# Finer interleaving of vector work in the top-p diffusion search, and a four-slot, two-pass weight split in the filter stage

A Trainium2 kernel in raw Bass, reviewed for correctness before it was run.

## The reference

~~~python
import numpy as np
import jax
import jax.numpy as jnp
def _softmax(x, axis=-1):
    return jax.nn.softmax(x, axis=axis)
def _gelu(x):
    return jax.nn.gelu(x, approximate=True)
def _silu(x):
    return jax.nn.silu(x)
def _sigmoid(x):
    return jax.nn.sigmoid(x)
def _layernorm(x, axis=-1, eps=1e-5):
    m = jnp.mean(x, axis=axis, keepdims=True)
    v = jnp.var(x, axis=axis, keepdims=True)
    return (x - m) / jnp.sqrt(v + eps)
def _scatter_add(tgt, idx, src, axis=0):
    return tgt.at[idx].add(src)
def _segment_sum(src, seg, n):
    return jax.ops.segment_sum(src, seg, n)
kernel_name = 'mk_adj_preln_d4_adj_256_8a90e8'
def setup_inputs(seed: int = 0):
    np.random.seed(seed)
    _w = jnp.asarray
    def _rec_inputs():
        import jax
        import jax.numpy as jnp
        _gk = jax.random.key(seed)
        x = -0.0005207 + 1.001 * jax.random.normal(jax.random.fold_in(_gk, 1), (2708, 256), jnp.float32)
        _a = jax.random.bernoulli(jax.random.fold_in(_gk, 2), 0.00590842, (2708, 2708))
        _a = jnp.logical_or(_a, jnp.swapaxes(_a, -1, -2))
        _a = jnp.logical_or(_a, jnp.eye(2708, dtype=bool))
        _af = _a.astype(jnp.float32)
        adj = _af
        return x, adj
    x, adj = _rec_inputs()
    def _L0_gnn_setup():
        import jax, jax.numpy as jnp
        import numpy as np
        NEG_INF = -9000000000000000.0
        ALPHA = 0.2
        key = jax.random.key(seed)
        ks = jax.random.split(key, 8)
        N, F = (8192, 256)
        h = jax.random.normal(ks[0], (N, F), dtype=jnp.float32)
        adj = jax.random.randint(ks[1], (N, N), 0, 2).astype(jnp.float32)
        W = jax.random.normal(ks[2], (F, F), dtype=jnp.float32) * 0.05
        a = jax.random.normal(ks[3], (2 * F, 1), dtype=jnp.float32) * 0.05
        w_ih = jax.random.normal(ks[4], (3 * F, F), dtype=jnp.float32) * 0.05
        w_hh = jax.random.normal(ks[5], (3 * F, F), dtype=jnp.float32) * 0.05
        b_ih = jax.random.normal(ks[6], (3 * F,), dtype=jnp.float32) * 0.05
        b_hh = jax.random.normal(ks[7], (3 * F,), dtype=jnp.float32) * 0.05
        return {'h': h, 'adj': adj, 'W': W, 'a': a, 'w_ih': w_ih, 'w_hh': w_hh, 'b_ih': b_ih, 'b_hh': b_hh}
    _L0_gnn_all = _L0_gnn_setup()
    _L0_gnn_in = {k: v for k, v in _L0_gnn_all.items() if k in ('W', 'a', 'w_ih', 'w_hh', 'b_ih', 'b_hh', )}
    del _L0_gnn_all
    def _L1_gnn_setup():
        import jax, jax.numpy as jnp
        import numpy as np
        N = 8192
        D_IN = 256
        D_OUT = 256
        key = jax.random.key(seed)
        k1, k2, k3 = jax.random.split(key, 3)
        input = jax.random.normal(k1, (N, D_IN), dtype=jnp.float32)
        adjacencyMatrix = jax.random.uniform(k2, (N, N), dtype=jnp.float32)
        W = jax.random.normal(k3, (D_OUT, D_IN), dtype=jnp.float32) * (1.0 / np.sqrt(D_IN))
        return {'input': input, 'adjacencyMatrix': adjacencyMatrix, 'W': W}
    _L1_gnn_all = _L1_gnn_setup()
    _L1_gnn_in = {k: v for k, v in _L1_gnn_all.items() if k in ('W', )}
    del _L1_gnn_all
    def _L2_gnn_setup():
        import jax, jax.numpy as jnp
        import numpy as np
        D_IN = 256
        D_ATTN = 64
        STEPS = 2
        TOP_P = 0.9
        TAU = 1.0
        LN_EPS = 1e-05
        N_NODES = 8192
        def _top_p_attention(X, W1, W2, W3):
            q = X @ W1.T @ W2.T
            k = X @ W3.T
            logits = q @ k.T / TAU
            probs = jax.nn.softmax(logits, axis=-1)
            idx = jnp.argsort(-probs, axis=-1)
            sp = jnp.take_along_axis(probs, idx, axis=-1)
            cs = jnp.cumsum(sp, axis=-1)
            keep_sorted = cs - sp < TOP_P
            rows = jnp.arange(probs.shape[0])[:, None]
            mask = jnp.zeros(probs.shape, dtype=bool).at[rows, idx].set(keep_sorted)
            A = probs * mask
            return A / jnp.maximum(A.sum(-1, keepdims=True), 1e-12)
        key = jax.random.key(seed)
        ks = jax.random.split(key, 8)
        N, d, da, steps = (N_NODES, D_IN, D_ATTN, STEPS)
        X = jax.random.normal(ks[0], (N, d), dtype=jnp.float32)
        S = jax.random.uniform(ks[1], (N, N), dtype=jnp.float32)
        W1 = jax.random.normal(ks[2], (da, d), dtype=jnp.float32) / np.sqrt(d)
        W2 = jax.random.normal(ks[3], (da, da), dtype=jnp.float32) / np.sqrt(da)
        W3 = jax.random.normal(ks[4], (da, d), dtype=jnp.float32) / np.sqrt(d)
        U1 = jax.random.normal(ks[5], (steps, d, d), dtype=jnp.float32) / np.sqrt(d)
        U2 = jax.random.normal(ks[6], (steps, d, d), dtype=jnp.float32) / np.sqrt(d)
        ln_g = jnp.ones((d,), dtype=jnp.float32)
        ln_b = jnp.zeros((d,), dtype=jnp.float32)
        return {'X': X, 'S': S, 'W1': W1, 'W2': W2, 'W3': W3, 'U1': U1, 'U2': U2, 'ln_g': ln_g, 'ln_b': ln_b}
    _L2_gnn_all = _L2_gnn_setup()
    _L2_gnn_in = {k: v for k, v in _L2_gnn_all.items() if k in ('W1', 'W2', 'W3', 'U1', 'U2', 'ln_g', 'ln_b', )}
    del _L2_gnn_all
    def _L3_gnn_setup():
        import jax, jax.numpy as jnp
        import numpy as np
        N = 20000
        D = 256
        F = 256
        K = F // 8
        key = jax.random.key(seed)
        k1, k2, k3, k4, k5 = jax.random.split(key, 5)
        h = jax.random.normal(k1, (N, D), dtype=jnp.float32)
        adj = jax.random.uniform(k2, (N, N), dtype=jnp.float32)
        W1 = jax.random.normal(k3, (D, K), dtype=jnp.float32) * 0.05
        W2 = jax.random.normal(k4, (K, D, F), dtype=jnp.float32) * 0.05
        b = jax.random.normal(k5, (K, F), dtype=jnp.float32) * 0.05
        return {'h': h, 'adj': adj, 'W1': W1, 'W2': W2, 'b': b}
    _L3_gnn_all = _L3_gnn_setup()
    _L3_gnn_in = {k: v for k, v in _L3_gnn_all.items() if k in ('W1', 'W2', 'b', )}
    del _L3_gnn_all
    return {
        "x": x,
        "adj": adj,
        "L0_gnn_W": _L0_gnn_in["W"],
        "L0_gnn_a": _L0_gnn_in["a"],
        "L0_gnn_w_ih": _L0_gnn_in["w_ih"],
        "L0_gnn_w_hh": _L0_gnn_in["w_hh"],
        "L0_gnn_b_ih": _L0_gnn_in["b_ih"],
        "L0_gnn_b_hh": _L0_gnn_in["b_hh"],
        "L1_gnn_W": _L1_gnn_in["W"],
        "L2_gnn_W1": _L2_gnn_in["W1"],
        "L2_gnn_W2": _L2_gnn_in["W2"],
        "L2_gnn_W3": _L2_gnn_in["W3"],
        "L2_gnn_U1": _L2_gnn_in["U1"],
        "L2_gnn_U2": _L2_gnn_in["U2"],
        "L2_gnn_ln_g": _L2_gnn_in["ln_g"],
        "L2_gnn_ln_b": _L2_gnn_in["ln_b"],
        "L3_gnn_W1": _L3_gnn_in["W1"],
        "L3_gnn_W2": _L3_gnn_in["W2"],
        "L3_gnn_b": _L3_gnn_in["b"],
    }
def reference(x, adj, L0_gnn_W, L0_gnn_a, L0_gnn_w_ih, L0_gnn_w_hh, L0_gnn_b_ih, L0_gnn_b_hh, L1_gnn_W, L2_gnn_W1, L2_gnn_W2, L2_gnn_W3, L2_gnn_U1, L2_gnn_U2, L2_gnn_ln_g, L2_gnn_ln_b, L3_gnn_W1, L3_gnn_W2, L3_gnn_b):
    import jax
    import jax.numpy as jnp
    def _L0_gnn_ref(h, adj, W, a, w_ih, w_hh, b_ih, b_hh):
        import jax, jax.numpy as jnp
        import numpy as np
        NEG_INF = -9000000000000000.0
        ALPHA = 0.2
        F_out = W.shape[1]
        Wh = h @ W
        src = Wh @ a[:F_out]
        dst = Wh @ a[F_out:]
        e = jax.nn.leaky_relu(src + dst.T, ALPHA)
        att = jnp.where(adj > 0, e, NEG_INF)
        att = jax.nn.softmax(att, axis=1)
        h_prime = att @ Wh
        gi = h_prime @ w_ih.T + b_ih
        gh = h @ w_hh.T + b_hh
        i_r, i_z, i_n = jnp.split(gi, 3, axis=1)
        h_r, h_z, h_n = jnp.split(gh, 3, axis=1)
        r = jax.nn.sigmoid(i_r + h_r)
        z = jax.nn.sigmoid(i_z + h_z)
        n = jnp.tanh(i_n + r * h_n)
        return (1.0 - z) * n + z * h
    def _L1_gnn_ref(input, adjacencyMatrix, W):
        import jax, jax.numpy as jnp
        import numpy as np
        N = 8192
        D_IN = 256
        D_OUT = 256
        d_inv_sqrt = jnp.sum(adjacencyMatrix, axis=1) ** (-0.5)
        A_norm = adjacencyMatrix * d_inv_sqrt[:, None] * d_inv_sqrt[None, :]
        h = A_norm @ input
        return h @ W.T
    def _L2_gnn_ref(X, S, W1, W2, W3, U1, U2, ln_g, ln_b):
        import jax, jax.numpy as jnp
        import numpy as np
        D_IN = 256
        D_ATTN = 64
        STEPS = 2
        TOP_P = 0.9
        TAU = 1.0
        LN_EPS = 1e-05
        N_NODES = 8192
        def _top_p_attention(X, W1, W2, W3):
            q = X @ W1.T @ W2.T
            k = X @ W3.T
            logits = q @ k.T / TAU
            probs = jax.nn.softmax(logits, axis=-1)
            idx = jnp.argsort(-probs, axis=-1)
            sp = jnp.take_along_axis(probs, idx, axis=-1)
            cs = jnp.cumsum(sp, axis=-1)
            keep_sorted = cs - sp < TOP_P
            rows = jnp.arange(probs.shape[0])[:, None]
            mask = jnp.zeros(probs.shape, dtype=bool).at[rows, idx].set(keep_sorted)
            A = probs * mask
            return A / jnp.maximum(A.sum(-1, keepdims=True), 1e-12)
        N = X.shape[0]
        R = S + jnp.eye(N, dtype=X.dtype)
        R = R / R.sum(-1, keepdims=True)
        Z = jnp.zeros_like(X)
        Xf = X
        Xa = X
        for n in range(STEPS):
            A = _top_p_attention(Xa, W1, W2, W3)
            Xf = R @ Xf
            Xa = A @ Xa
            Z = Z + Xf @ U1[n].T + Xa @ U2[n].T
        h = X + Z
        mu = h.mean(-1, keepdims=True)
        var = jnp.mean((h - mu) ** 2, axis=-1, keepdims=True)
        return (h - mu) / jnp.sqrt(var + LN_EPS) * ln_g + ln_b
    def _L3_gnn_ref(h, adj, W1, W2, b):
        import jax, jax.numpy as jnp
        import numpy as np
        N = 20000
        D = 256
        F = 256
        K = F // 8
        node = h @ W1
        hw = jnp.einsum('nc,kcf->nkf', h, W2)
        x = jnp.einsum('nk,nkf->nf', node, hw)
        x = adj @ x
        x = x + node @ b
        return jax.nn.relu(x)
    h = jnp.maximum(_layernorm(x, axis=-1), 0.0)
    x = x + _L0_gnn_ref(h, adj, L0_gnn_W, L0_gnn_a, L0_gnn_w_ih, L0_gnn_w_hh, L0_gnn_b_ih, L0_gnn_b_hh)
    h = jnp.maximum(_layernorm(x, axis=-1), 0.0)
    x = x + _L1_gnn_ref(h, adj, L1_gnn_W)
    h = jnp.maximum(_layernorm(x, axis=-1), 0.0)
    x = x + _L2_gnn_ref(h, adj, L2_gnn_W1, L2_gnn_W2, L2_gnn_W3, L2_gnn_U1, L2_gnn_U2, L2_gnn_ln_g, L2_gnn_ln_b)
    h = jnp.maximum(_layernorm(x, axis=-1), 0.0)
    x = x + _L3_gnn_ref(h, adj, L3_gnn_W1, L3_gnn_W2, L3_gnn_b)
    return x
_drawn_inputs = setup_inputs
def setup_inputs(seed=0):
    import zlib
    import numpy as np
    out = dict(_drawn_inputs(seed))
    spreads = {'L2_gnn_ln_g': (1.0, 0.2), 'L2_gnn_ln_b': (0.0, 0.1)}
    factors = {'L0_gnn_a': 6.162, 'L0_gnn_b_hh': 2.715, 'L3_gnn_b': 8.0}
    for name, (base, spread) in spreads.items():
        noise = np.random.default_rng([zlib.crc32(name.encode()), seed]).standard_normal(out[name].shape)
        drawn = base * np.exp(spread * noise) if base else spread * noise
        out[name] = jnp.asarray(drawn.astype(out[name].dtype))
    for name, factor in factors.items():
        out[name] = (out[name] * factor).astype(out[name].dtype)
    return out
~~~

## The kernel before

This version passed the check below.

Parts that the change does not touch are left out, as marked.

~~~python
import concourse.bass as bass
from concourse import mybir
from contextlib import ExitStack
F32 = mybir.dt.float32
F16 = mybir.dt.float16
BF16 = mybir.dt.bfloat16
F8 = mybir.dt.float8e4
I32 = mybir.dt.int32
ALU = mybir.AluOpType
ACT = mybir.ActivationFunctionType
AX = mybir.AxisListType
N, D = 2708, 256
T = -(-N // 128)
NP = T * 128
DA = 64
K3 = 32
BANK = 512
CB = BANK // 128
CHUNKS = [(b, min(CB, T - b)) for b in range(0, T, CB)]
NCH = len(CHUNKS)
LCH = [(c, min(BANK, N - c)) for c in range(0, N, BANK)]
NL = len(LCH)
SH = 1024.0
SP = 8192.0
SX = 8.0
SW = 4096.0
EPS = 1e-5
TOP_P = 0.9
SLOPE = 0.2
LOWEST = 0x38000000
ROUNDING = 2e-6
Z90 = 1.2815516
ACT_ROUNDS = 2
PLAIN, ROUNDS, MORE = 3, 7, 2
BITS = 27
# ... lines 36 to 68 left out
def reuse(eng, sem, t, per=1, buffers=2):
    if not (isinstance(t, int) and t < buffers):
        eng.wait_ge(sem, t * per + (1 - buffers) * per)
def moved(eng, sem, t, k):
    eng.wait_ge(sem[k], t * 8 + (16 - 8 * k))
def reuse_moved(eng, sem, t, k):
# ... lines 75 to 82 left out
class Core:
    def __init__(self, nc, ctx):
        self.nc = nc
        sb = self.sb = lambda name, shape, dt=F32, c=ctx: c.enter_context(nc.sbuf_tensor(name, shape, dt))
# ... lines 87 to 95 left out
        self.bank = [ctx.enter_context(nc.psum_tensor(f"bank{b}", [128, BANK], F32)) for b in range(8)]
        self.fences = {e: ctx.enter_context(nc.semaphore(n)) for n, e in
                       (("act_fence", nc.scalar), ("pe_fence", nc.tensor), ("dve_fence", nc.vector),
                        ("pool_fence", nc.gpsimd))}
    def fence(self, eng):
        eng.sem_inc(self.fences[eng], 1)
def constants(core, x):
    nc = core.nc
    with nc.cleanup_on_exit(), ExitStack() as ctx:
        x_loaded = nc.alloc_semaphore("x_loaded")
        zeroed = nc.alloc_semaphore("zeroed")
# ... lines 107 to 129 left out
def layernorm(core, name, src, relu=True, parts=False, scale_rows=None, affine=None, x_kept=None):
    nc, X, H, HL = core.nc, core.X, core.H, core.HL
    with nc.cleanup_on_exit(), ExitStack() as ctx:
        sem = {k: nc.alloc_semaphore(f"{name}_{k}")
# ... lines 134 to 151 left out
        def _(dve):
# ... lines 153 to 172 left out
            def low(t, k):
                dve.wait_ge(sem["hi_done"], t + 1)
                dve.tensor_tensor(lo(HL, t), u[k][:], hi(HL, t), ALU.subtract).then_inc(sem["lo_done"], 1)
            def scale_and_add(t, k):
                dve.wait_ge(sem["rows_done"], t + 1)
# ... lines 178 to 187 left out
        def _(act):
# ... lines 189 to 191 left out
            def rows(t, k):
                act.activation(cols(H, t), cols(src, t), ACT.Relu if relu else ACT.Identity,
                               bias=cols(nmr, t, 1), scale=cols(rstd, t, 1)).then_inc(sem["rows_done"], 1)
            def high(t, k):
                act.wait_ge(sem["scaled"], t + 1)
                core.fence(act)
                act.activation(hi(HL, t), u[k][:], ACT.Copy).then_inc(sem["hi_done"], 1)
            pipelined(act, [(0, rows), (1, high)] if parts else [(0, rows)])
def load_weight(sp, sem, dst, dram, rows=128):
# ... lines 201 to 214 left out
def attention_features(core, HLw, S, dB, dpB, dmin, W, a):
    nc, HL, idh = core.nc, core.HL, core.idh
    xt_bank, wh_bank = core.bank[0:2], core.bank[2:4]
    with nc.cleanup_on_exit(), ExitStack() as ctx:
        sem = lambda n: nc.alloc_semaphore(f"wh_{n}")
# ... lines 220 to 253 left out
        def _(act):
            def evacuate(t, k):
                reuse(act, wh_ready, t)
                act.wait_ge(xt_ready, t + 1)
                act.activation(xT[k][:], xt_bank[k][:, 0:D], ACT.Copy, scale=1 / SH).then_inc(xT_ready, 1)
            def high(t, k):
                act.wait_ge(wh_ready, t + 1)
                core.fence(act)
                act.activation(hi(HLw, t), wh_bank[k][:, 0:D], ACT.Copy, scale=SH).then_inc(hi_done, 1)
            pipelined(act, [(0, evacuate), (1, high)])
            for n, (b, m) in enumerate(CHUNKS):
                act.wait_ge(stored, n + 1)
                act.activation(dB[:, b * 128:(b + m) * 128], xt_bank[n % 2][:, 0:m * 128],
                               ACT.Copy).then_inc(dB_done, 1)
        @block.vector
        def _(dve):
            dve.wait_ge(loaded, 32)
            def rest(t, k):
                ps = wh_bank[k][:, 0:D]
                reuse(dve, scored, t, 2)
                dve.wait_ge(hi_done, t + 1)
                dve.scalar_tensor_tensor(out=lo(HLw, t), in0=ps, scalar=SH, in1=hi(HLw, t),
                                         op0=ALU.mult, op1=ALU.subtract)
                for e in range(2):
                    dve.scalar_tensor_tensor(out=scr[:, e * D:e * D + D], in0=ps, scalar=1.0, in1=aB[:, e * D:e * D + D],
# ... lines 279 to 281 left out
                dve.tensor_copy(S[:, bass.ds(t, 1)], sd[:, 2 * k:2 * k + 1]).then_inc(scored, 1)
                dve.tensor_copy(dcol[:, bass.ds(t, 1)], sd[:, 2 * k + 1:2 * k + 2]).then_inc(scored, 1)
            pipelined(dve, [(0, rest)])
            dve.wait_ge(scored, 2 * T)
            dve.tensor_copy(rep[:].rearrange("p (t n) -> p t n", t=T),
                            dcol[:].unsqueeze(2).to_broadcast([128, T, 128])).then_inc(rep_ready, 1)
            dve.wait_ge(dB_done, NCH)
            c = Chain(dve, tail)
            c(dve.tensor_reduce(out=dmin[:], in_=dB[:, 0:N], op=ALU.min, axis=AX.X))
            c(dve.tensor_scalar(dmin[:], dmin[:], -1.0, None, ALU.add))
            dve.tensor_scalar(dpB[:], dB[:], dmin[:, 0:1], None, ALU.subtract)
def high_parts(act, bank, PhT, pT_ready, hi_done, t, also=None):
    for n, (b, m) in enumerate(CHUNKS):
        act.wait_ge(pT_ready, t * NCH + n + 1)
        act.activation(PhT[:, b * 128:(b + m) * 128], bank[n % len(bank)][:, 0:m * 128],
                       ACT.Copy, scale=SP).then_inc(hi_done, 1)
        if also:
            also(n, b, m)
def low_parts(dve, bank, PhT, PlT, hi_done, lo_done, t):
    for n, (b, m) in enumerate(CHUNKS):
        dve.wait_ge(hi_done, t * NCH + n + 1)
        dve.scalar_tensor_tensor(out=PlT[:, b * 128:(b + m) * 128], in0=bank[n % len(bank)][:, 0:m * 128],
                                 scalar=SP, in1=PhT[:, b * 128:(b + m) * 128],
                                 op0=ALU.mult, op1=ALU.subtract).then_inc(lo_done, 1)
def transpose_rows(pe, bank, P, idf, lo_done, pT_ready, t, also=None):
    nb = len(bank)
    for n, (b, m) in enumerate(CHUNKS):
        if not (isinstance(t, int) and t * NCH + n < nb):
            pe.wait_ge(lo_done, t * NCH + n + 1 - nb)
        for j in range(m):
            last = pe.transpose(bank[n % nb][:, j * 128:j * 128 + 128],
                                P[:, (b + j) * 128:(b + j) * 128 + 128], idf[:])
        last.then_inc(pT_ready, 1)
        if also:
            also(n, b, m)
def probabilities_times(pe, ps, PhT, PlT, V):
    for j in range(T):
        blk = slice(j * 128, j * 128 + 128)
        vh, vl = V[:, j * 2 * D:j * 2 * D + D], V[:, j * 2 * D + D:j * 2 * D + 2 * D]
        pe.matmul(ps, PhT[:, blk], vh, start=j == 0, stop=False)
        pe.matmul(ps, PhT[:, blk], vl, start=False, stop=False)
        last = pe.matmul(ps, PlT[:, blk], vh, start=False, stop=j == T - 1)
    return last
def adjacency_times(pe, ps, a8, V, start=True):
    for j in range(T):
        for part in range(2):
            last = pe.matmul(ps, a8[:, j * 128:j * 128 + 128],
                             V[:, (2 * j + part) * D:(2 * j + part) * D + D],
                             start=start and j == 0 and part == 0, stop=j == T - 1 and part == 1)
    return last
def gat_gru(core, HLw, S, dpB, dmin, adj, adjT8, w_ih, w_hh, b_ih, b_hh):
    nc, X, H = core.nc, core.X, core.H
    p_bank, (a_bank, pv_bank, xt_bank, rz_bank, n_bank) = core.bank[0:3], core.bank[3:8]
    with nc.cleanup_on_exit(), ExitStack() as ctx:
        sem = lambda n: nc.alloc_semaphore(f"gat_{n}")
# ... lines 337 to 349 left out
        A = [sb(f"A{k}", [128, NP]) for k in range(2)]
        P = [sb(f"P{k}", [128, NP]) for k in range(2)]
# ... lines 352 to 366 left out
        def _(sp):
# ... lines 368 to 375 left out
            def store(t, k):
                sp.wait_ge(a8_done, t * NCH + NCH)
                sp.dma_start(adjT8[bass.ds(t * 128, 128), :], a8[k][:].bitcast(F16)).then_inc(a8_stored[k], 16)
            pipelined(sp, [(0, load), (2, store)])
# ... lines 380 to 386 left out
        def _(dve):
# ... lines 388 to 406 left out
            def probabilities(t, k):
                dve.wait_ge(exp_done, t * 2 + 2)
                dve.tensor_tensor(P[k][:, 0:N], P[k][:, 0:N], E2[:], ALU.max).then_inc(merged, 1)
                dve.wait_ge(merged, t + 1)
                dve.scalar_tensor_tensor(out=P[k][:, 0:N], in0=P[k][:, 0:N], scalar=1.0, in1=A[k][:, 0:N],
                                         op0=ALU.mult, op1=ALU.mult, accum_out=sk(k, 7)).then_inc(p_ready, 1)
            def lows(t, k):
                low_parts(dve, p_bank, PhT[k], PlT[k], hi_done, lo_done, t)
            def take_product(t, k):
# ... lines 416 to 432 left out
            def candidate(t, k):
# ... lines 434 to 437 left out
                dve.scalar_tensor_tensor(out=inn[k][:], in0=hn[k][:], scalar=0.5, in1=inn[k][:],
                                         op0=ALU.mult, op1=ALU.add).then_inc(pre_n, 1)
            def update(t, k):
                dve.wait_ge(n_done, t + 1)
                c = Chain(dve, gru_steps, t * 3)
# ... lines 443 to 451 left out
        def _(act):
            def exps(t, k):
                reuse(act, merged, t, buffers=1)
                act.wait_ge(small, t * 7 + 7)
                act.activation(E2[:], P[k][:, 0:N], ACT.Exp, bias=sk(k, 6), scale=SLOPE).then_inc(exp_done, 1)
                act.activation(P[k][:, 0:N], P[k][:, 0:N], ACT.Exp, bias=sk(k, 5)).then_inc(exp_done, 1)
            def transposed(t, k):
                def adjacency(n, b, m):
                    act.wait_ge(aT_ready, t * NCH + n + 1)
                    core.fence(act)
                    act.activation(a8[k][:, b * 128:(b + m) * 128], a_bank[:, 0:m * 128], ACT.Copy,
# ... lines 463 to 466 left out
            def features(t, k):
                reuse(act, gates_ready, t)
                act.wait_ge(xt_ready, t + 1)
                act.activation(xT[k][:], xt_bank[:], ACT.Copy).then_inc(xT_ready, 1)
            def sigmoids(t, k):
                act.wait_ge(gates_read, t * 3 + 3)
                act.activation(rz[k][:], rz[k][:], ACT.Tanh, scale=0.5).then_inc(rz_done, 1)
            def tanh(t, k):
                act.wait_ge(pre_n, t + 1)
# ... lines 476 to 478 left out
        def _(pe):
            pe.wait_ge(padded, 2)
            pe.wait_ge(loaded, 64)
            def transposes(t, k):
                def adjacency(n, b, m):
                    if not (isinstance(t, int) and t * NCH + n < 1):
                        pe.wait_ge(a8_done, t * NCH + n)
                    for j in range(m):
                        last = pe.transpose(a_bank[:, j * 128:j * 128 + 128],
# ... lines 488 to 491 left out
            def product(t, k):
                reuse(pe, hp_ready, t, 3, buffers=1)
                pe.wait_ge(lo_done, t * NCH + NCH)
                pe.wait_ge(a8_done, t * NCH + NCH)
                core.fence(pe)
                probabilities_times(pe, pv_bank[:, 0:D], PhT[k], PlT[k], HLw)
# ... lines 498 to 517 left out
def degrees(core):
    nc, deg = core.nc, core.deg
    with nc.cleanup_on_exit(), ExitStack() as ctx:
        root_ready, newton, step = (nc.alloc_semaphore(f"deg_{n}") for n in ("root", "newton", "step"))
# ... lines 522 to 532 left out
def gcn(core, adjT8, W):
    nc, X, HL = core.nc, core.X, core.HL
    y_bank, t_bank, o_bank = core.bank[0:2], core.bank[2:4], core.bank[4:6]
    with nc.cleanup_on_exit(), ExitStack() as ctx:
        sem = lambda n: nc.alloc_semaphore(f"gcn_{n}")
# ... lines 538 to 573 left out
        def _(act):
            def evacuate(t, k):
                reuse(act, o_ready, t)
                act.wait_ge(yt_ready, t + 1)
                act.activation(yT[k][:], t_bank[k][:, 0:D], ACT.Copy, scale=1 / SH).then_inc(yT_ready, 1)
            pipelined(act, [(1, evacuate)])
        @block.vector
        def _(dve):
            def scale(t, k):
                reuse(dve, yt_ready, t)
                dve.wait_ge(y_ready, t + 1)
# ... lines 585 to 590 left out
def keys(core, name, src, kT, W3, x_kept=None):
    nc = core.nc
    t_bank, k_bank = core.bank[0:2], core.bank[2:4]
    with nc.cleanup_on_exit(), ExitStack() as ctx:
        sem = lambda n: nc.alloc_semaphore(f"{name}_{n}")
# ... lines 596 to 622 left out
        def _(act):
            def evacuate(t, k):
                reuse(act, k_ready, t)
                act.wait_ge(xt_ready, t + 1)
                act.activation(xT[k][:], t_bank[k][:, 0:D], ACT.Copy, scale=1 / SH).then_inc(xT_ready, 1)
            pipelined(act, [(0, evacuate)])
        @block.vector
# ... lines 630 to 635 left out
def diffusion_step(core, name, srcA, srcF, dstA, dstF, kT, adjT8, W1, W2, U1, U2):
# ... lines 637 to 639 left out
    with nc.cleanup_on_exit(), ExitStack() as ctx:
        sem = lambda n: nc.alloc_semaphore(f"{name}_{n}")
# ... lines 642 to 655 left out
        E = [[sb(f"E{q}{j}", [128, N + 1]) for j in range(2)] for q in range(2)]
        M = [core.X[:, j * NP:(j + 1) * NP] for j in range(2)]
# ... lines 658 to 730 left out
        def _(pe):
            pe.wait_ge(loaded, 64)
            pe.wait_ge(padded, 3)
            def multiply(p, q):
                for j in range(2):
# ... lines 736 to 738 left out
                    reuse(pe, u_added, t, buffers=1)
                    pe.wait_ge(lo_done, t * NCH + NCH)
                    moved(pe, a8_loaded, t, j)
                    core.fence(pe)
# ... lines 743 to 746 left out
                    reuse(pe, vT_ready, t, buffers=1)
                    pe.wait_ge(taken, t * 2 + 2)
                    for i, a in enumerate((va, va, vf, vf)):
                        last = pe.transpose(xt_bank[:, i * 128:i * 128 + 128],
# ... lines 751 to 755 left out
            def logits(p, q):
                for j in range(2):
# ... lines 758 to 769 left out
                    for n, (c, m) in enumerate(LCH):
                        if not (isinstance(t, int) and t * NL + n < 2):
                            pe.wait_ge(l_done, t * NL + n - 1)
                        pe.matmul(l_bank[n % 2][:, 0:m], qT[:], kT[:, c:c + m],
                                  start=True, stop=True).then_inc(l_ready, 1)
            pipelined(pe, [(0, logits), (2, multiply)], T // 2)
        @block.scalar
        def _(act):
# ... lines 778 to 780 left out
            def products(t):
                act.wait_ge(taken, t * 2 + 2)
                if dstA is not None:
                    core.fence(act)
                    act.activation(hi(dstA, t), va[:], ACT.Copy).then_inc(v_hi, 1)
                    act.activation(hi(dstF, t), vf[:], ACT.Copy).then_inc(v_hi, 1)
                act.wait_ge(vt_ready, t + 1)
                act.activation(vT[:], xt_bank[:], ACT.Copy, scale=1 / SH).then_inc(vT_ready, 1)
            def logits(p, q):
                reuse(act, p_ready, p, 2)
                for j in range(2):
                    t = p * 2 + j
                    act.wait_ge(q_ready, t * 3 + 1)
                    act.activation(xT[:], q_bank[:, 0:D], ACT.Copy, scale=1 / SH).then_inc(q_done, 1)
                    act.wait_ge(q_ready, t * 3 + 2)
                    act.activation(q1[:], q_bank[0:DA, 2 * 128:3 * 128], ACT.Copy).then_inc(q_done, 1)
                    act.wait_ge(q_ready, t * 3 + 3)
                    act.activation(qT[:], q_bank[0:DA, 3 * 128:], ACT.Copy).then_inc(q_done, 1)
                    for n, (c, m) in enumerate(LCH):
                        act.wait_ge(l_ready, t * NL + n + 1)
                        act.activation(E[q][j][:, c:c + m], l_bank[n % 2][:, 0:m], ACT.Copy).then_inc(l_done, 1)
            def moments_of(p, q):
                for j in range(2):
                    t = p * 2 + j
                    act.wait_ge(l_done, t * NL + NL)
                    for i, (func, sums) in enumerate(((ACT.Identity, sl), (ACT.Square, sq))):
                        for h in range(2):
# ... lines 808 to 814 left out
            def exponentials(p, q):
                act.wait_ge(top8_done, p * 2 + 2)
                act.activation(of(nm, q), top8[:, 16 * q:16 * q + 16:8], ACT.Copy, scale=-1.0).then_inc(neg_max, 2)
                act.wait_ge(neg_max, p * 2 + 2)
                for j in range(2):
                    e8 = top8[:, 16 * q + 8 * j:16 * q + 8 * j + 8]
                    act.activation(E[q][j][:, 0:N], E[q][j][:, 0:N], ACT.Exp, bias=at(nm, q, j),
                                   accum_out=at(Z, q, j))
                    act.activation(e8, e8, ACT.Exp, bias=at(nm, q, j)).then_inc(exp_done, 1)
            def guess(p, q):
                act.wait_ge(guessed, p * 3 + 3)
                act.activation(of(t0, q), of(t0, q), ACT.Exp).then_inc(exp_done, 1)
                act.activation(of(r0, q), of(r0, q), ACT.Exp, scale=0.5).then_inc(exp_done, 1)
            def sums(p, q, n):
                if n == 0:
                    act.wait_ge(exp_done, p * 4 + 4)
                    act.wait_ge(moments, p * 8 + 8)
                else:
                    act.wait_ge(begun, p + 1)
                core.fence(act)
                for j in range(2):
                    t = at(t0, q, j) if n == 0 else state[q][n][:, j:j + 1]
                    for i, (func, a) in enumerate(((ACT.Relu, under), (ACT.Sign, signs))):
                        if n or j or i:
                            act.wait_ge(summed, p * 8 + n * 4 + j * 2 + i)
                            core.fence(act)
                        act.activation(junk[:].bitcast(F8), E[q][j][:, 0:N], func, bias=t, scale=-1.0, saturate=False,
                                       accum_out=a[:, 4 * n + 2 * q + j:4 * n + 2 * q + j + 1]
                                       ).then_inc(summed, 1)
            pipelined(act, [(0, logits), (2, lambda p, q: highs(p * 2)), (0, moments_of), (0, exponentials),
                            (2, lambda p, q: products(p * 2)), (0, guess), (0, lambda p, q: sums(p, q, 0)),
                            (2, lambda p, q: highs(p * 2 + 1)), (0, lambda p, q: sums(p, q, 1)),
                            (2, lambda p, q: products(p * 2 + 1))], T // 2)
        @block.vector
        def _(dve):
            def lows(t, j):
                low_parts(dve, p_bank, PhT, PlT, hi_done, lo_done, t)
            def take(t, j):
                reuse(dve, vt_ready, t, buffers=1)
                if dstA is not None:
                    reuse(dve, v_lo, t, 2, buffers=1)
                dve.wait_ge(pv_ready, t + 1)
                dve.tensor_scalar(va[:], pv_bank[:, 0:D], at(rk, 0, j), 1 / SP, ALU.mult,
                                  ALU.mult).then_inc(taken, 1)
                dve.tensor_scalar(vf[:], f_bank[:, 0:D], cols(core.rdeg1, t, 1), None,
                                  ALU.mult).then_inc(taken, 1)
                dve.wait_ge(taken, t * 2 + 2)
                if dstA is not None:
                    dve.wait_ge(v_hi, t * 2 + 2)
                    dve.tensor_tensor(lo(dstA, t), va[:], hi(dstA, t), ALU.subtract).then_inc(v_lo, 1)
                    dve.tensor_tensor(lo(dstF, t), vf[:], hi(dstF, t), ALU.subtract).then_inc(v_lo, 1)
            def update(t, j):
                dve.wait_ge(u_ready, t + 1)
                dve.tensor_tensor(cols(H, t), cols(H, t), pv_bank[:, D:], ALU.add).then_inc(u_added, 1)
            def column(a, j):
                return a[:, j:j + 1]
            def below(s, q, j, S):
                return s(dve.scalar_tensor_tensor(out=low[:], in0=E[q][j][:, 0:N + 1], scalar=column(S, j),
                                                  in1=E[q][j][:, 0:N + 1], op0=ALU.is_lt, op1=ALU.mult,
                                                  accum_out=S[:, 2 + j:3 + j]))
            def running_sums(s, values):
                for j in range(2):
                    v = values[:, 8 * j:8 * j + 8]
                    s(dve.tensor_tensor_scan(out=run8[:, 8 * j:8 * j + 8], data0=v, data1=v, initial=0.0,
                                             op0=ALU.add, op1=ALU.bypass))
            def reaching(s, values, excess):
                for j in range(2):
                    blk = slice(8 * j, 8 * j + 8)
                    s(dve.scalar_tensor_tensor(out=sel8[:, blk], in0=run8[:, blk], scalar=column(excess, j),
                                               in1=values[:, blk], op0=ALU.is_ge, op1=ALU.mult))
            def largest_selected(s, out):
                s(dve.tensor_reduce(out=out, in_=sel8[:].rearrange("p (j e) -> p j e", j=2), op=ALU.max,
                                    axis=AX.X))
            def excess_from_sums(s, q, n):
# ... lines 889 to 892 left out
                s.after()
                s(dve.tensor_tensor(need[:], need[:], of(under, 2 * n + q), ALU.subtract))
                s.after()
                s(dve.tensor_tensor(y, need[:], drop[q][:], ALU.add))
                s.after()
            def next_threshold(s, q, n, least=None):
                S, Snext = state[q][n % 2], state[q][1 - n % 2]
                t, y = S[:, 0:2], S[:, 2:4]
                s(dve.scalar_tensor_tensor(out=need[:], in0=t, scalar=3.5, in1=y, op0=ALU.mult, op1=ALU.subtract))
                if least is None:
                    s(dve.tensor_scalar(lower[:], t, 0.4, None, ALU.mult))
# ... lines 904 to 1020 left out
            def more(q, n):
# ... lines 1022 to 1025 left out
                with dve.If(unanswered > 0):
# ... lines 1027 to 1029 left out
                    S = state[q][n % 2]
# ... lines 1031 to 1041 left out
                    if n == ROUNDS:
                        verify(q, verified)
            def begin(p, q):
                dve.wait_ge(summed, p * 8 + 4)
                core.fence(dve)
# ... lines 1047 to 1067 left out
            def top_p(p, q, others):
# ... lines 1069 to 1080 left out
                with dve.If(bad > 0):
                    more(q, ROUNDS)
                    for j in range(2):
                        dve.sem_clear(flag)
                        still_bad = any_row(Chain(dve, flag), column(wrong, j))
                        with dve.If(still_bad > 0):
# ... lines 1087 to 1092 left out
                            c(dve.scalar_tensor_tensor(out=column(rq, j), in0=column(kept, j),
                                                       scalar=1 + ROUNDING, in1=column(target[q], j),
                                                       op0=ALU.mult, op1=ALU.is_lt))
                            c(dve.tensor_tensor(column(need, j), column(need, j), column(rq, j), ALU.max))
                            dve.sem_clear(flag)
                            unsolved = any_row(Chain(dve, flag), column(need, j))
                            with dve.If(unsolved > 0):
                                exact_threshold(q, j)
                                dve.sem_clear(exact)
                                number_ties(Chain(dve, exact), q, j)
                            dve.sem_clear(exact)
                            split_ties(Chain(dve, exact), q, j)
                dve.sem_clear(search)
                c = Chain(dve, search)
                c(dve.scalar_tensor_tensor(out=need[:], in0=of(Z, q), scalar=1e-12, in1=kept[:],
                                           op0=ALU.mult, op1=ALU.max))
                dve.reciprocal(rk[:, 0:2], need[:]).then_inc(p_ready, 2)
                dve.wait_ge(p_ready, p * 2 + 2)
            rk = recips
            dve.memset(flags[:], 0.0).then_inc(flag, 1)
            dve.wait_ge(flag, 1)
            def step(p, q, search=True, last=True, first=True, leftover=True):
                def others(n):
                    before = (p - 1) * 2
                    if n == 2 and leftover:
                        update(before - 1, 1)
                    if n == 4 and last:
                        lows(before, 0)
                    if n == 4 and first:
                        largest(p + 1, 1 - q)
                    if n == 5 and last:
                        take(before, 0)
                    if n == 6 and last:
                        update(before, 0)
                        lows(before + 1, 1)
                    if n == 6 and first:
                        begin(p + 1, 1 - q)
                    if n == "end" and last:
                        take(before + 1, 1)
                if search:
                    top_p(p, q, others)
                else:
                    for n in (2, 4, 5, 6, "end"):
                        others(n)
            def largest(p, q):
                for j in range(2):
                    t = p * 2 + j
                    dve.wait_ge(l_done, t * NL + NL)
                    core.fence(dve)
                    dve.max(top8[:, 16 * q + 8 * j:16 * q + 8 * j + 8], E[q][j][:, 0:N]).then_inc(top8_done, 1)
            G = T // 2
            largest(0, 0)
            begin(0, 0)
            step(0, 0, last=False, leftover=False)
            step(1, 1, leftover=False)
            with dve.Fori(0, (G - 3) // 2, 1) as i:
                for u in range(2):
                    step(i * 2 + 2 + u, u)
            for p in range(2 + (G - 3) // 2 * 2, G):
                step(p, p % 2, first=p + 1 < G)
            step(G, G % 2, search=False, first=False)
            update(2 * G - 1, 1)
def filters(core, X3, W1, W2, b):
    nc, H, HL = core.nc, core.H, core.HL
    xt_bank, n_bank, w_bank = core.bank[0:2], core.bank[2:4], core.bank[4:8]
    KF = K3 * D
    with nc.cleanup_on_exit(), ExitStack() as ctx:
        sem = lambda n: nc.alloc_semaphore(f"fil_{n}")
        sb = lambda n, s, d=F32: core.sb(f"fil_{n}", s, d, ctx)
        raw_loaded = [sem(f"raw_loaded{k}") for k in range(2)]
        loaded, w_scaled, w_hi, w_lo = (sem(n) for n in ("loaded", "w_scaled", "w_hi", "w_lo"))
        xt_ready, xT_ready, xT_lo, node_ready, node_done, nb_ready, nb_done = (
            sem(n) for n in ("xt_ready", "xT_ready", "xT_lo", "node_ready", "node_done", "nb_ready", "nb_done"))
        hw_ready, weighted, scaled, x_hi, x_lo = (
            sem(n) for n in ("hw_ready", "weighted", "scaled", "x_hi", "x_lo"))
        w1, bsb = sb("w1", [128, 2 * K3]), sb("b", [K3, D])
        PIECE = 2 * D
        raw = [sb(f"raw{k}", [128, PIECE]) for k in range(2)]
        wh, wl = sb("wh", [128, 2 * KF], F16), sb("wl", [128, 2 * KF], F16)
        xT = [sb(f"xT{k}", [128, D]) for k in range(2)]
        xTh = [sb(f"xTh{k}", [128, D], F16) for k in range(2)]
        xTl = [sb(f"xTl{k}", [128, D], F16) for k in range(2)]
        node = [sb(f"node{k}", [128, K3]) for k in range(2)]
        nodeT = [sb(f"nodeT{k}", [K3, 128]) for k in range(2)]
        acc = [sb(f"acc{k}", [128, D]) for k in range(2)]
        PIECES = 2 * KF // PIECE
        block = ctx.enter_context(nc.Block())
        @block.sync
        def _(sp):
            load_weight(sp, loaded, w1, W1)
            sp.dma_start(bsb[:], b).then_inc(loaded, 16)
            for n in range(PIECES):
                c, col = n * PIECE // KF, n * PIECE % KF
                if n >= 2:
                    sp.wait_ge(w_scaled, n - 1)
                    sp.wait_ge(w_lo, n - 1)
                sp.dma_start(raw[n % 2][:], W2[c * 128:c * 128 + 128, col:col + PIECE]).then_inc(raw_loaded[n % 2], 16)
        @block.vector
        def _(dve):
            for n in range(PIECES):
                blk = slice(n * PIECE, n * PIECE + PIECE)
                moved(dve, raw_loaded, n, n % 2)
                dve.tensor_scalar(raw[n % 2][:], raw[n % 2][:], SW, None, ALU.mult).then_inc(w_scaled, 1)
                dve.wait_ge(w_hi, n + 1)
                dve.tensor_tensor(wl[:, blk], raw[n % 2][:], wh[:, blk], ALU.subtract).then_inc(w_lo, 1)
            def lows(t, k):
                reuse(dve, hw_ready, t, W3C)
                dve.wait_ge(xT_ready, t * 2 + 2)
                dve.tensor_tensor(xTl[k][:], xt_bank[k][:, 0:D], xTh[k][:], ALU.subtract).then_inc(xT_lo, 1)
            def weigh(t, k):
                dve.wait_ge(node_done, t * 2 + 2)
                reuse(dve, x_lo, t)
                c = Chain(dve, weighted, t * K3)
                for n in range(K3):
                    ps = w_bank[n // 2 % 4][:, n % 2 * D:n % 2 * D + D]
                    if n % 2 == 0:
                        dve.wait_ge(hw_ready, t * W3C + n // 2 + 1)
                    if n == 0:
                        c(dve.tensor_scalar(acc[k][:], ps, node[k][:, 0:1], None, ALU.mult))
                    else:
                        c(dve.scalar_tensor_tensor(out=acc[k][:], in0=ps, scalar=node[k][:, n:n + 1],
                                                   in1=acc[k][:], op0=ALU.mult, op1=ALU.add))
                dve.tensor_scalar(acc[k][:], acc[k][:], SX / (SH * SW), None, ALU.mult).then_inc(scaled, 1)
            def low(t, k):
                dve.wait_ge(x_hi, t + 1)
                dve.tensor_tensor(lo(X3, t), acc[k][:], hi(X3, t), ALU.subtract).then_inc(x_lo, 1)
            def bias(t, k):
                dve.wait_ge(nb_ready, t + 1)
                dve.tensor_scalar(cols(H, t), n_bank[k][:, D:], 1.0, None, ALU.mult).then_inc(nb_done, 1)
            pipelined(dve, [(2, bias), (2, weigh), (3, low), (0, lows)])
        @block.scalar
        def _(act):
            for n in range(PIECES):
                act.wait_ge(w_scaled, n + 1)
                act.activation(wh[:, n * PIECE:(n + 1) * PIECE], raw[n % 2][:], ACT.Copy).then_inc(w_hi, 1)
            def features(t, k):
                reuse(act, hw_ready, t, W3C)
                act.wait_ge(xt_ready, t + 1)
                act.activation(xT[k][:], xt_bank[k][:, 0:D], ACT.Copy, scale=1 / SH).then_inc(xT_ready, 1)
                act.activation(xTh[k][:], xt_bank[k][:, 0:D], ACT.Copy).then_inc(xT_ready, 1)
            def nodes(t, k):
                reuse(act, scaled, t)
                act.wait_ge(node_ready, t + 1)
                act.activation(node[k][:], n_bank[k][:, 0:K3], ACT.Copy).then_inc(node_done, 1)
                act.activation(nodeT[k][:], n_bank[k][0:K3, 128:256], ACT.Copy).then_inc(node_done, 1)
            def high(t, k):
                act.wait_ge(scaled, t + 1)
                core.fence(act)
                act.activation(hi(X3, t), acc[k][:], ACT.Copy).then_inc(x_hi, 1)
            pipelined(act, [(0, features), (1, nodes), (2, high)])
        @block.tensor
        def _(pe):
            pe.wait_ge(loaded, 32)
# ... lines 1246 to 1259 left out
            def products(t, k):
                pe.wait_ge(xT_lo, t + 1)
                if isinstance(t, int) and t == 0:
                    pe.wait_ge(w_lo, PIECES)
                for n in range(W3C):
                    if not (isinstance(t, int) and t * W3C + n < 4):
                        pe.wait_ge(weighted, t * K3 + 2 * n - 6)
                    for c in range(2):
# ... lines 1268 to 1273 left out
def gather(core, X3, adjT8, out):
    nc, X, H = core.nc, core.X, core.H
    with nc.cleanup_on_exit(), ExitStack() as ctx:
        sem = lambda n: nc.alloc_semaphore(f"out_{n}")
# ... lines 1278 to 1294 left out
        def _(pe):
            def product(t, k):
                reuse(pe, summed, t)
                moved(pe, a8_loaded, t, k)
                core.fence(pe)
                adjacency_times(pe, core.bank[k][:, 0:D], a8[k], X3).then_inc(ready, 1)
            pipelined(pe, [(0, product)])
        @block.vector
        def _(dve):
            def add(t, k):
# ... lines 1305 to 1309 left out
                dve.scalar_tensor_tensor(out=y[k][:], in0=y[k][:], scalar=0.0, in1=cols(X, t),
                                         op0=ALU.max, op1=ALU.add).then_inc(finished, 1)
            pipelined(dve, [(0, add)])
def build(nc, x, adj, L0_W, L0_a, L0_w_ih, L0_w_hh, L0_b_ih, L0_b_hh, L1_W, L2_W1, L2_W2, L2_W3, L2_U1, L2_U2,
          L2_g, L2_b, L3_W1, L3_W2, L3_b, out):
    with ExitStack() as whole:
        core = Core(nc, whole)
        adjT8 = nc.dram_tensor("adjT8", [NP, NP // 2], F16, kind="Internal").ap()
        x_kept = nc.dram_tensor("x_kept", [NP, D], F32, kind="Internal").ap()
# ... lines 1319 to 1345 left out
def kernel(**inputs):
# ... lines 1347 to 1375 left out
    for name, a in arrays.items():
        fed[f"in_{name}"] = rows(a)
        args.append(nc.dram_tensor(f"in_{name}", a.shape, mybir.dt.from_np(a.dtype), kind="ExternalInput").ap())
    args.append(nc.dram_tensor("out_0", (NP, D), F32, kind="ExternalOutput").ap())
# ... lines 1380 to 1382 left out
~~~

## The change

In the diffusion step, the vector engine's low-part subtractions, top-8 maxima and high/low split of the product are cut into smaller pieces. They are spread over the search rounds, so the scalar and tensor engines get work earlier and the vector engine waits less. The split's second half becomes `take_low`, issued one slot after `take`, when the scalar engine has already produced the high half. In `filters`, the separate scaling pass over W2 is folded into the scalar copy (`scale=SW`) and the vector subtraction, with pieces twice as large in four rotating buffers.

~~~diff
--- before.py
+++ after.py
@@ -296,10 +296,10 @@
         act.activation(PhT[:, b * 128:(b + m) * 128], bank[n % len(bank)][:, 0:m * 128],
                        ACT.Copy, scale=SP).then_inc(hi_done, 1)
         if also:
             also(n, b, m)
-def low_parts(dve, bank, PhT, PlT, hi_done, lo_done, t):
-    for n, (b, m) in enumerate(CHUNKS):
+def low_parts(dve, bank, PhT, PlT, hi_done, lo_done, t, first=0, last=NCH):
+    for n, (b, m) in list(enumerate(CHUNKS))[first:last]:
         dve.wait_ge(hi_done, t * NCH + n + 1)
         dve.scalar_tensor_tensor(out=PlT[:, b * 128:(b + m) * 128], in0=bank[n % len(bank)][:, 0:m * 128],
                                  scalar=SP, in1=PhT[:, b * 128:(b + m) * 128],
                                  op0=ALU.mult, op1=ALU.subtract).then_inc(lo_done, 1)
@@ -846,10 +846,10 @@
                             (2, lambda p, q: highs(p * 2 + 1)), (0, lambda p, q: sums(p, q, 1)),
                             (2, lambda p, q: products(p * 2 + 1))], T // 2)
         @block.vector
         def _(dve):
-            def lows(t, j):
-                low_parts(dve, p_bank, PhT, PlT, hi_done, lo_done, t)
+            def lows(t, first, last):
+                low_parts(dve, p_bank, PhT, PlT, hi_done, lo_done, t, first, last)
             def take(t, j):
                 reuse(dve, vt_ready, t, buffers=1)
                 if dstA is not None:
                     reuse(dve, v_lo, t, 2, buffers=1)
@@ -857,10 +857,11 @@
                 dve.tensor_scalar(va[:], pv_bank[:, 0:D], at(rk, 0, j), 1 / SP, ALU.mult,
                                   ALU.mult).then_inc(taken, 1)
                 dve.tensor_scalar(vf[:], f_bank[:, 0:D], cols(core.rdeg1, t, 1), None,
                                   ALU.mult).then_inc(taken, 1)
-                dve.wait_ge(taken, t * 2 + 2)
+            def take_low(t, j):
                 if dstA is not None:
+                    dve.wait_ge(taken, t * 2 + 2)
                     dve.wait_ge(v_hi, t * 2 + 2)
                     dve.tensor_tensor(lo(dstA, t), va[:], hi(dstA, t), ALU.subtract).then_inc(v_lo, 1)
                     dve.tensor_tensor(lo(dstF, t), vf[:], hi(dstF, t), ALU.subtract).then_inc(v_lo, 1)
             def update(t, j):
@@ -1114,35 +1115,41 @@
             def step(p, q, search=True, last=True, first=True, leftover=True):
                 def others(n):
                     before = (p - 1) * 2
                     if n == 2 and leftover:
+                        take_low(before - 1, 1)
                         update(before - 1, 1)
-                    if n == 4 and last:
-                        lows(before, 0)
-                    if n == 4 and first:
-                        largest(p + 1, 1 - q)
+                    if n == 4:
+                        for i in range(3):
+                            if last:
+                                lows(before, 2 * i, 2 * i + 2)
+                            if first and i < 2:
+                                largest(p + 1, 1 - q, i)
                     if n == 5 and last:
                         take(before, 0)
-                    if n == 6 and last:
-                        update(before, 0)
-                        lows(before + 1, 1)
-                    if n == 6 and first:
-                        begin(p + 1, 1 - q)
+                    if n == 6:
+                        if last:
+                            take_low(before, 0)
+                            update(before, 0)
+                            lows(before + 1, 0, 2)
+                        if first:
+                            begin(p + 1, 1 - q)
+                        if last:
+                            lows(before + 1, 2, NCH)
                     if n == "end" and last:
                         take(before + 1, 1)
                 if search:
                     top_p(p, q, others)
                 else:
                     for n in (2, 4, 5, 6, "end"):
                         others(n)
-            def largest(p, q):
-                for j in range(2):
-                    t = p * 2 + j
-                    dve.wait_ge(l_done, t * NL + NL)
-                    core.fence(dve)
-                    dve.max(top8[:, 16 * q + 8 * j:16 * q + 8 * j + 8], E[q][j][:, 0:N]).then_inc(top8_done, 1)
+            def largest(p, q, j):
+                dve.wait_ge(l_done, (p * 2 + j) * NL + NL)
+                core.fence(dve)
+                dve.max(top8[:, 16 * q + 8 * j:16 * q + 8 * j + 8], E[q][j][:, 0:N]).then_inc(top8_done, 1)
             G = T // 2
-            largest(0, 0)
+            for j in range(2):
+                largest(0, 0, j)
             begin(0, 0)
             step(0, 0, last=False, leftover=False)
             step(1, 1, leftover=False)
             with dve.Fori(0, (G - 3) // 2, 1) as i:
@@ -1150,25 +1157,26 @@
                     step(i * 2 + 2 + u, u)
             for p in range(2 + (G - 3) // 2 * 2, G):
                 step(p, p % 2, first=p + 1 < G)
             step(G, G % 2, search=False, first=False)
+            take_low(2 * G - 1, 1)
             update(2 * G - 1, 1)
 def filters(core, X3, W1, W2, b):
     nc, H, HL = core.nc, core.H, core.HL
     xt_bank, n_bank, w_bank = core.bank[0:2], core.bank[2:4], core.bank[4:8]
     KF = K3 * D
+    PIECE, RAWS = 4 * D, 4
     with nc.cleanup_on_exit(), ExitStack() as ctx:
         sem = lambda n: nc.alloc_semaphore(f"fil_{n}")
         sb = lambda n, s, d=F32: core.sb(f"fil_{n}", s, d, ctx)
-        raw_loaded = [sem(f"raw_loaded{k}") for k in range(2)]
-        loaded, w_scaled, w_hi, w_lo = (sem(n) for n in ("loaded", "w_scaled", "w_hi", "w_lo"))
+        raw_loaded = [sem(f"raw_loaded{k}") for k in range(RAWS)]
+        loaded, w_hi, w_lo = (sem(n) for n in ("loaded", "w_hi", "w_lo"))
         xt_ready, xT_ready, xT_lo, node_ready, node_done, nb_ready, nb_done = (
             sem(n) for n in ("xt_ready", "xT_ready", "xT_lo", "node_ready", "node_done", "nb_ready", "nb_done"))
         hw_ready, weighted, scaled, x_hi, x_lo = (
             sem(n) for n in ("hw_ready", "weighted", "scaled", "x_hi", "x_lo"))
         w1, bsb = sb("w1", [128, 2 * K3]), sb("b", [K3, D])
-        PIECE = 2 * D
-        raw = [sb(f"raw{k}", [128, PIECE]) for k in range(2)]
+        raw = [sb(f"raw{k}", [128, PIECE]) for k in range(RAWS)]
         wh, wl = sb("wh", [128, 2 * KF], F16), sb("wl", [128, 2 * KF], F16)
         xT = [sb(f"xT{k}", [128, D]) for k in range(2)]
         xTh = [sb(f"xTh{k}", [128, D], F16) for k in range(2)]
         xTl = [sb(f"xTl{k}", [128, D], F16) for k in range(2)]
@@ -1182,20 +1190,19 @@
             load_weight(sp, loaded, w1, W1)
             sp.dma_start(bsb[:], b).then_inc(loaded, 16)
             for n in range(PIECES):
                 c, col = n * PIECE // KF, n * PIECE % KF
-                if n >= 2:
-                    sp.wait_ge(w_scaled, n - 1)
-                    sp.wait_ge(w_lo, n - 1)
-                sp.dma_start(raw[n % 2][:], W2[c * 128:c * 128 + 128, col:col + PIECE]).then_inc(raw_loaded[n % 2], 16)
+                if n >= RAWS:
+                    sp.wait_ge(w_lo, n - RAWS + 1)
+                sp.dma_start(raw[n % RAWS][:],
+                             W2[c * 128:c * 128 + 128, col:col + PIECE]).then_inc(raw_loaded[n % RAWS], 16)
         @block.vector
         def _(dve):
             for n in range(PIECES):
                 blk = slice(n * PIECE, n * PIECE + PIECE)
-                moved(dve, raw_loaded, n, n % 2)
-                dve.tensor_scalar(raw[n % 2][:], raw[n % 2][:], SW, None, ALU.mult).then_inc(w_scaled, 1)
                 dve.wait_ge(w_hi, n + 1)
-                dve.tensor_tensor(wl[:, blk], raw[n % 2][:], wh[:, blk], ALU.subtract).then_inc(w_lo, 1)
+                dve.scalar_tensor_tensor(out=wl[:, blk], in0=raw[n % RAWS][:], scalar=SW, in1=wh[:, blk],
+                                         op0=ALU.mult, op1=ALU.subtract).then_inc(w_lo, 1)
             def lows(t, k):
                 reuse(dve, hw_ready, t, W3C)
                 dve.wait_ge(xT_ready, t * 2 + 2)
                 dve.tensor_tensor(xTl[k][:], xt_bank[k][:, 0:D], xTh[k][:], ALU.subtract).then_inc(xT_lo, 1)
@@ -1222,10 +1229,11 @@
             pipelined(dve, [(2, bias), (2, weigh), (3, low), (0, lows)])
         @block.scalar
         def _(act):
             for n in range(PIECES):
-                act.wait_ge(w_scaled, n + 1)
-                act.activation(wh[:, n * PIECE:(n + 1) * PIECE], raw[n % 2][:], ACT.Copy).then_inc(w_hi, 1)
+                act.wait_ge(raw_loaded[n % RAWS], n // RAWS * 16 + 16)
+                act.activation(wh[:, n * PIECE:(n + 1) * PIECE], raw[n % RAWS][:], ACT.Copy,
+                               scale=SW).then_inc(w_hi, 1)
             def features(t, k):
                 reuse(act, hw_ready, t, W3C)
                 act.wait_ge(xt_ready, t + 1)
                 act.activation(xT[k][:], xt_bank[k][:, 0:D], ACT.Copy, scale=1 / SH).then_inc(xT_ready, 1)
~~~

## The check

The check is the build for the chip, then a run in the instruction-level simulator with its race detector on. The run must end, and the outputs must be finite and agree with the reference within bounds. The ways it can end:

A. it passes
B. a data race: two accesses to the same memory (SBUF, PSUM or DRAM) that nothing orders, a PSUM bank conflict among them
C. a semaphore race: a wait that different increments can meet, or an increment or clear that is not ordered with a wait and can change what the wait sees
D. deadlock or hang: instructions wait on each other for ever, whether the build finds the cycle, the simulator stops, or the run times out
E. NaN or inf turns up in an output or on the way
F. wrong values: finite, but they differ from the reference by more than the check allows
G. a read of memory that was never written or still holds another tile's data, or an access out of bounds
H. the build refuses the kernel: no space, an operand or instruction that the hardware rules do not allow, or a check of the builder such as low-precision accumulation
I. the chip stops the program with an error

## The review, before the run

Sizes: T = 22, NCH = 6, NL = 6, G = 11, PIECES = 16384/1024 = 16.

**`lows` coverage and counts.** At n = 4 the slices are 0:2, 2:4 and 4:6; at n = 6 they are 0:2 and 2:6. Each tile still makes six `lo_done` increments in chunk order. `gat_gru` keeps the defaults. All visible calls of `lows` and `largest` use the new signatures.

**Deadlock at n = 4.** The scalar order is logits(p+1), highs(before), moments, exponentials(p+1). Both `largest` calls need only `l_done`, which comes before highs. A transpose of chunk n waits for the low of chunk n − nb. With two banks, which the eight-bank budget suggests, chunks 4 and 5 need lows 2 and 3, issued before `largest(…, 1)`. Exponentials need `top8_done` of both halves, and neither half depends on exponentials. No cycle.

**Deadlock at n = 6.** `begin(p+1)` waits for `summed` at (p+1)·8+4, from `sums(…, 0)`, which the scalar engine runs before highs(before+1). While `begin` runs, the scalar engine may stall at chunk 4 for want of low 2. `begin` does not visibly need anything later on that engine. The remaining lows follow, and then `sums(…, 1)` gets `begun`.

**`take` / `take_low`.** The order is take(before) at 5, take_low(before) at 6, take(before+1) at "end", and take_low(before−1) at 2 of the next step. For step p+1, before−1 = 2p−1, which is the odd tile just taken. Step 1 has no leftover, step 2 handles tile 1, and the explicit tail call handles tile 21. Every tile is covered once.
- `va`/`vf` are single buffers. `take(t)` waits for `v_lo` ≥ 2t, which implies `v_hi`, so the scalar reads are over. It also waits for `vt_ready` ≥ t for the transposes.
- The `v_hi` wait adds no new dependency. The `update` after it waits for `u_ready`, which already lies behind the same `products` call.
- `take_low` touches no PSUM. `pv_bank` and `f_bank` remain guarded by `taken` and `u_added`.

**Dropped self-wait on `taken`.** With dstA None the vector engine no longer waits for `taken`. Otherwise the odd tile's wait now falls after `dve.reciprocal(rk[:, 0:2], …)`, which overwrites the scalar that `take` read. This is a read before a later write on one engine. The passing version has only a related shape in `exps`: one activation reads `P[k]` and the next overwrites it with no wait between, but that one also reads `P[k]` itself, in place, while the reciprocal does not read `rk`. A chained instruction, issued after `take` and waited for, completes before the reciprocal. A same-engine read after write would need a semaphore (the Trainium skill, "VectorE: DVE Perf Modes"); `take_low` does read `va`, and it keeps that wait. The search cannot have depended on the old waits, since `step(0, 0, last=False…)` runs without any take.

**Filter buffers.** Piece n reuses slot n % 4 after `w_lo` ≥ n−3, which is the subtraction of piece n−4. That subtraction waited for `w_hi`, so the scalar read is finished too. The old code relied on the same transitive order. The vector engine reads `raw` after `w_hi`, hence after the scalar engine's `raw_loaded` wait.

**DMA counts.** The thresholds are 16, 32, 48 and 64 per slot. The next DMA on a slot is issued only after that slot's previous wait has passed, so no partial increments mix. No visible use of `w_scaled` remains. The tensor engine still waits for `w_lo` = PIECES.

**Numerics.** SW = 4096 is a power of two, so scaling inside the copy and inside the subtraction gives the same values as before. Scaled weights are about 205 in standard deviation, far below the f16 limit.

**Space.** `raw` grows from 4 to 16 KiB per partition. `wh` and `wl` take 64 KiB, and the stage takes about 89 KiB. X, H, HL and X3 take 22 KiB each, giving about 177 KiB plus constants. About 208 KiB is usable (the Trainium skill, "SBUF — State Buffer"), and one more 22 KiB tensor would still fit.

Least trust: the overwrite of `rk` after the last `take`, then the SBUF total, because the allocations in `build` are not shown.

A 86%, B 5%, C 1%, D 3%, E 0.5%, F 1%, G 0.5%, H 2.5%, I 0.5%

Forecast: A.

## The result

The version passed the check.

## Why

The build, the simulator run and the race detector gave no complaint. The version before also passed, so the points below are the changed lines and the order they set against unchanged ones.

**Maxima between lows.** At n = 4 the vector engine issues lows 0:2, `largest(…, 0)`, lows 2:4, `largest(…, 1)`, lows 4:6. `largest` waits only for `l_done`. In both other queues the increments behind it come first: the tensor list is `[(0, logits), (2, multiply)]`, and the scalar list puts `logits` before `highs(p * 2)`. A scalar engine stalled in `highs` therefore cannot hold `largest` back.

**`begin` between lows.** It waits for `summed` at (p+1)·8+4. The scalar list runs `sums(p, q, 0)` before `highs(p * 2 + 1)`, so lows 2:NCH of that tile are not needed first. Had the list put those highs first, `begin` could have waited for increments behind chunks whose lows stood after it.

**Chunk counts.** Waits on `lo_done` are totals such as `t * NCH + NCH`. The slices 0:2, 2:4, 4:6 and 0:2, 2:NCH give six increments per tile, in chunk order. A missing chunk would leave the tensor engine waiting; swapped slices would break the pairing of count and chunk, and with two transpose banks would hang, since chunk n is transposed only after the low of chunk n − 2.

**`take` and `take_low`.** When `dstA` exists, `take(t)` waits for `v_lo` ≥ 2t. In step p, `take_low(2p−3)` at n = 2 brings the count to 4p−4, which is what `take(2p−2)` asks at n = 5. `take_low(2p−2)` at n = 6 brings it to 4p−2, which is what `take(2p−1)` asks at "end". One `take_low` placed after the next `take` would make the vector engine wait for its own later increment. The added `take_low(2 * G - 1, 1)` finishes tile 21; without it that tile's low half would not be written when `dstA` exists.

**Filter slots.** Each of four slots has its own semaphore and receives four DMAs of 16. The scalar engine waits for `n // RAWS * 16 + 16`. The old helper `moved`, with `t * 8 + (16 - 8 * k)`, would ask 48 of slot 0 at n = 4. That slot would have 32, and its next load (n = 8) waits for `w_lo` ≥ 5, so the stage would hang. `sp.wait_ge(w_lo, n - RAWS + 1)` frees a slot after the subtraction of piece n−4, which itself followed `w_hi`. One less would let the load race that subtraction.

**Numbers and space.** SW is 4096, a power of two, so folding the scale into both readers changes no rounding. Four `raw` buffers take 16 KiB per partition; the pass shows that the build found room.

**Not settled.** The result does not name which of the `dve.If` repair branches ran. The exact place of "end" within `top_p` and the number of transpose banks stand in lines left out. The slips above were not run, and no timing was shown.

## On a chip

The odd tile's `take` reads `rk`, and with the immediate `taken` wait gone `dve.reciprocal(rk[:, 0:2], …)` follows on the same engine without a wait on `taken`; the chained instruction that writes `need` stands between them. The Trainium skill, "VectorE: DVE Perf Modes", reports stale same-engine reads after writes between consecutive instructions with no semaphore, and says that one intervening instruction removes them, but it does not measure this opposite order, a read followed by an overwrite. A chip run of that pair is not shown.

## The review in hindsight

The forecast was right. The deciding step was to set the new vector order against the scalar list: `largest` needs only `l_done`, and `sums(…, 0)` stands before highs(before+1), so neither inserted wait depends on lows issued after it. Counting the `take_low` calls closed another risk.

The argument for the dropped `taken` wait had parts of unequal weight. The chained instruction on `need` does stand before the reciprocal in the printed code. `step(0, 0, last=False…)` runs without a take, so it was rightly used for the search's own steps; it says nothing of a take's read of `rk` against the reciprocal. The precedent in `exps` is on the scalar engine, not the vector engine. The review did name this place as deserving least trust, which was fitting.

The SBUF sum was a sound estimate with the allocations in `build` left out, and the build found room, though no total was shown.

## What to carry to other kernels

When work on one engine is cut up and interleaved, write down each inserted wait and find its increments in the other engines' queues; they must not stand behind anything the waiting engine issues later. Recount totals per tile when a loop is split, and check first and last trips for pieces moved into the next step. When a ring grows from two buffers to four, redo the semaphore thresholds and the reuse distance together. A wait removed for speed may also have ordered a later overwrite, so look for that as well as for the read it was written for.
